# A change to a kernel

A Trainium2 kernel in raw Bass. Each change is traced through the code before it is run; then its result is given, and at the end why.

## The inputs

From the reference program:

~~~python
kernel_name = 'mk_gnn_preln_d4_gnn_r32_91e867'
~~~

The reference program's inputs, by name, type and shape:

~~~text
x: float32 [3125, 96]
src: int32 [100000]
dst: int32 [100000]
edge_attr_32: float32 [100000, 32]
edge_attr_96: float32 [100000, 96]
L1_gnn_W1: float32 [96, 96]
L1_gnn_b1: float32 [96]
L1_gnn_W2: float32 [96, 96]
L1_gnn_b2: float32 [96]
L1_gnn_W3: float32 [96, 96]
L1_gnn_b3: float32 [96]
L2_gnn_W1: float32 [96, 96]
L2_gnn_b1: float32 [96]
L2_gnn_W2: float32 [96, 96]
L2_gnn_b2: float32 [96]
L3_gnn_mW1: float32 [128, 96]
L3_gnn_mb1: float32 [96]
L3_gnn_mW2: float32 [96, 96]
L3_gnn_mb2: float32 [96]
L3_gnn_gW1: float32 [128, 96]
L3_gnn_gb1: float32 [96]
L3_gnn_gW2: float32 [96, 1]
L3_gnn_gb2: float32 [1]
L3_gnn_uW1: float32 [192, 96]
L3_gnn_ub1: float32 [96]
L3_gnn_uW2: float32 [96, 96]
L3_gnn_ub2: float32 [96]
L3_gnn_ln_g: float32 [96]
L3_gnn_ln_b: float32 [96]
~~~

## The kernel

This version passes the check below. Parts that the changes do not touch are left out, as marked.

~~~python
import concourse.bass as bass
from concourse import mybir
from contextlib import ExitStack
N = 3125
D = 96
DE = 32
E = 100000
NP = 125
NT = N // NP
EP = 128
GT = 8
NG = 98
# ... lines 13 to 15 left out
CW = N + 3
BANK = 512
# ... lines 18 to 25 left out
SPAN = 64
RING = 7
LAG = 2
WIDE = 3
KEPT = 6
SLOTS = 3
STEPS = 8191
WIN = 20
NW = -(-N // WIN)
# ... lines 35 to 39 left out
GROUPS = [(m, min(4, NT - m)) for m in range(0, NT, 4)]
# ... lines 41 to 55 left out
        self.engine, self.sem, self.count = engine, sem, 0
# ... lines 57 to 85 left out
    def sb(self, name, shape, dt):
        return self.ctx.enter_context(self.nc.sbuf_tensor(f"{self.stage}_{name}", shape, dt))
    def ps(self, name, shape, dt):
        return self.ctx.enter_context(self.nc.psum_tensor(f"{self.stage}_{name}", shape, dt))
    def sem(self, name):
        return self.ctx.enter_context(self.nc.semaphore(f"{self.stage}_{name}"))
def count_edges(nc, g, x, src, dst, dst_groups):
    with ExitStack() as ctx:
# ... lines 94 to 117 left out
        before = low[:, 2600:2728]
# ... lines 119 to 121 left out
        first = low[:NG, 2800:2800 + NW]
        last = low[:NG, 3000:3000 + NW]
# ... lines 124 to 129 left out
        sums = m.ps("sums", [128, WB, BANK], F32)
# ... lines 131 to 135 left out
        parts = m.sem("parts"); turned = m.sem("turned"); spans = m.sem("spans"); rows = m.sem("rows")
# ... lines 137 to 187 left out
        def _(act):
            def empty(w, b, wide, end):
                act.wait_ge(used, end + 2)
                to = g["counts"][0:NP, :].rearrange("p (h w) -> p h w", w=CW)[:, :, bass.ds(w * WIN, wide)]
# ... lines 192 to 205 left out
        def _(dve):
# ... lines 207 to 213 left out
            wide = [NG, NW, GT]
# ... lines 215 to 277 left out
            at, tile, band, upto, turn = (dve.alloc_register(k) for k in ("at", "tile", "band", "upto", "turn"))
# ... lines 279 to 311 left out
        def _(pe):
# ... lines 313 to 317 left out
            for a, (w0, n) in enumerate(part_w):
                nc.tensor.transpose(wins_ps[0:n, 256 * a:256 * a + NG], lo_part[:, w0:w0 + n], ident[0:NG, 0:NG])
                end = nc.tensor.transpose(wins_ps[0:n, 256 * a + 128:256 * a + 128 + NG], hi_part[:, w0:w0 + n],
# ... lines 321 to 333 left out
            at, upto, turn = (pe.alloc_register(k) for k in ("at", "upto", "turn"))
# ... lines 335 to 360 left out
            for m0 in range(NT):
                for k in range(NT):
                    at = k * CW + m0 * NP
                    end = nc.tensor.matmul(table_ps[:, m0:m0 + 1], g["counts"][0:NP, at:at + 128], ones[:, :],
                                           start=(k == 0), stop=(k == NT - 1))
            end.then_inc(degrees, 1)
def power_iterations(nc, g):
    with ExitStack() as ctx:
        m = Memory(nc, ctx, "hop")
        counts, x, h, t, s, indeg = (g[k] for k in ("counts", "x", "h", "t", "s", "indeg"))
        half = [g["work"][0:NP, NT * 2 * D * i:NT * 2 * D * (i + 1)].rearrange("p (t d) -> p t d", t=NT)
# ... lines 372 to 379 left out
        sums = m.ps("sums", [128, 8, BANK], F32)
# ... lines 381 to 387 left out
        def _(act):
# ... lines 389 to 391 left out
            def highs(seen, to):
                for q, (m0, n) in enumerate(GROUPS):
                    act.wait_ge(value, seen + (q + 1))
                    nc.scalar.activation(half[to][:, m0:m0 + n, 0:D], t[:, m0:m0 + n, :],
                                         ACT.Copy).then_inc(high, 1)
# ... lines 397 to 406 left out
        def _(dve):
# ... lines 408 to 419 left out
            for q, (m0, n) in enumerate(GROUPS):
                dve.wait_ge(high, q + 1)
                nc.vector.tensor_tensor(half[0][:, m0:m0 + n, D:2 * D], t[:, m0:m0 + n, :],
                                        half[0][:, m0:m0 + n, 0:D], ALU.subtract).then_inc(split, 1)
# ... lines 424 to 437 left out
            def hop(done, to):
                for q, (m0, n) in enumerate(GROUPS):
# ... lines 440 to 447 left out
                    nc.vector.tensor_tensor(v, v, h[:, m0:m0 + n, :], ALU.add).then_inc(value, 1)
                    dve.wait_ge(high, done + (q + 1 + ngr))
                    nc.vector.tensor_tensor(half[to][:, m0:m0 + n, D:2 * D], v, half[to][:, m0:m0 + n, 0:D],
                                            ALU.subtract).then_inc(split, 1)
# ... lines 452 to 456 left out
            for q, (m0, n) in enumerate(GROUPS):
                g0 = 4 * ((q + 1) % 2)
                v, to = t[:, m0:m0 + n, :], x[:, m0:m0 + n, :]
# ... lines 460 to 468 left out
        def _(pe):
            pe.wait_ge(set_up, 1)
            for m0 in range(NT):
                for k in range(NT):
                    last = nc.tensor.matmul(sums[:, 7, m0:m0 + 1], counts[0:NP, k * CW + m0 * NP:k * CW + m0 * NP + 128],
                                            ones[:, :], start=(k == 0), stop=(k == NT - 1))
            last.then_inc(degrees, 1)
            def hop(done, frm):
                for q, (m0, n) in enumerate(GROUPS):
                    g0 = 4 * ((q + frm) % 2)
                    pe.wait_ge(drained, done + (q + 1))
                    for i in range(n):
                        for k in range(NT):
                            if q == 0 and i == 0 and k % 4 == 0:
                                pe.wait_ge(split, done + (k // 4 + 1))
                            at = k * CW + (m0 + i) * NP
                            last = nc.tensor.matmul(sums[:, g0 + i, 0:2 * D], counts[0:NP, at:at + 128],
                                                    half[frm][:, k, :], start=(k == 0), stop=(k == NT - 1))
                    last.then_inc(summed, 1)
# ... lines 488 to 492 left out
def transpose_counts(nc, g, stage):
    with ExitStack() as ctx:
# ... lines 495 to 504 left out
        def _(dve):
            nc.vector.tensor_copy(ident[:, :], g["ident"][0:NP, 0:NP]).then_inc(made, 1)
            for c, (a, b, n) in enumerate(chunks):
                dve.wait_ge(full, c + 1)
                got = near[0:NP, c % 4, 0:512].rearrange("p (n w) -> p n w", w=128)[:, 0:n, 0:NP]
                if a is None:
                    for i in range(n):
                        last = nc.vector.tensor_copy(counts[:, b + i, (b + i) * NP:(b + i + 1) * NP], got[:, i, :])
                else:
                    last = nc.vector.tensor_copy(counts[:, b:b + n, a * NP:(a + 1) * NP], got)
                last.then_inc(near_out, 1)
        @block.scalar
        def _(act):
            for c, (a, b, n) in enumerate(chunks):
                if a is not None:
                    act.wait_ge(full, c + 1)
                    got = far[0:NP, c % 4, 0:512].rearrange("p (n w) -> p n w", w=128)[:, 0:n, 0:NP]
                    to = counts[:, a, b * NP:(b + n) * NP].rearrange("p (n w) -> p n w", w=NP)
                    nc.scalar.activation(to, got, ACT.Copy).then_inc(far_out, 1)
        @block.tensor
        def _(pe):
            pe.wait_ge(made, 1)
            for c, (a, b, n) in enumerate(chunks):
# ... lines 528 to 532 left out
                for i in range(n):
                    at = 128 * i
                    if a is None:
                        last = nc.tensor.transpose(near[0:NP, c % 4, at:at + NP],
                                                   counts[:, b + i, (b + i) * NP:(b + i + 1) * NP], ident[:, :])
                    else:
                        nc.tensor.transpose(near[0:NP, c % 4, at:at + NP],
                                            counts[:, a, (b + i) * NP:(b + i + 1) * NP], ident[:, :])
                        last = nc.tensor.transpose(far[0:NP, c % 4, at:at + NP],
                                                   counts[:, b + i, a * NP:(a + 1) * NP], ident[:, :])
                last.then_inc(full, 1)
def convolutions(nc, g, weights, biases):
    with ExitStack() as ctx:
        m = Memory(nc, ctx, "conv")
        counts, x, h, t, s, indeg = (g[k] for k in ("counts", "x", "h", "t", "s", "indeg"))
        parts = g["work"][0:NP, 0:NT * 3 * D].bitcast(BF16).rearrange("p (t d) -> p t d", t=NT)
# ... lines 549 to 551 left out
        sums = m.ps("sums", [128, 8, BANK], F32)
# ... lines 553 to 557 left out
        value = m.sem("value"); first = m.sem("first"); rest = m.sem("rest"); second = m.sem("second")
        split = m.sem("split"); summed = m.sem("summed"); drained = m.sem("drained"); passed = m.sem("passed")
# ... lines 560 to 562 left out
        def _(sp):
            for i in range(3):
                sp.dma_start(w_sb[:, i, :], weights[i]).then_inc(w_loaded[i], 16)
                sp.dma_start(b_sb[:, i, :], biases[i].unsqueeze(0).to_broadcast([NP, D])).then_inc(b_loaded[i], 16)
            rows = g["h_rows"].rearrange("(t p) d -> p t d", p=NP)
            for q, (m0, n) in enumerate(GROUPS):
                sp.wait_ge(normal, q + 1)
                sp.dma_start(rows[:, m0:m0 + n, :], h[:, m0:m0 + n, :]).then_inc(g["h_stored"], 16)
        @block.scalar
        def _(act):
            def split_parts(k, m0, n):
                act.wait_ge(value, k + 1)
                nc.scalar.activation(parts[:, m0:m0 + n, 0:D], t[:, m0:m0 + n, :], ACT.Copy).then_inc(first, 1)
                act.wait_ge(rest, k + 1)
                nc.scalar.activation(parts[:, m0:m0 + n, D:2 * D], h[:, m0:m0 + n, :], ACT.Copy).then_inc(second, 1)
            act.wait_ge(root_asked, 1)
            nc.scalar.activation(s[:, 2, :], s[:, 1, :], ACT.Sqrt).then_inc(root_done, 1)
            for c in range(3):
                for q, (m0, n) in enumerate(GROUPS):
                    k = c * ngr + q
                    act.wait_ge(turned, k + 1)
                    nc.scalar.activation(hT[:, q % 2, 0:n * NP].rearrange("p (n w) -> p n w", w=NP),
                                         sums[0:D, q % 2, 0:n * 128].rearrange("p (n w) -> p n w", w=128)[:, :, 0:NP],
                                         ACT.Copy).then_inc(turned_out, 1)
# ... lines 587 to 593 left out
        def _(dve):
# ... lines 595 to 598 left out
            for c in range(3):
                for q, (m0, n) in enumerate(GROUPS):
# ... lines 601 to 605 left out
                    dve.wait_ge(first, k + 1)
                    nc.vector.tensor_tensor(h[:, m0:m0 + n, :], t[:, m0:m0 + n, :], parts[:, m0:m0 + n, 0:D],
                                            ALU.subtract).then_inc(rest, 1)
                    dve.wait_ge(second, k + 1)
                    nc.vector.tensor_tensor(parts[:, m0:m0 + n, 2 * D:3 * D], h[:, m0:m0 + n, :],
                                            parts[:, m0:m0 + n, D:2 * D], ALU.subtract).then_inc(split, 1)
                dve.wait_ge(b_loaded[c], 16)
                for q, (m0, n) in enumerate(GROUPS):
# ... lines 614 to 624 left out
                    else:
                        to = x[:, m0:m0 + n, :]
                        link(nc.vector.tensor_tensor(to, to, v, ALU.add))
                        normalize_relu(nc, link, root_asked, root_done, dve, to, v, t[:, m0:m0 + n, :],
# ... lines 629 to 631 left out
        def _(pe):
            for c in range(3):
                pe.wait_ge(w_loaded[c], 16)
                def mix(q):
# ... lines 636 to 639 left out
                    for i in range(GROUPS[q][1]):
                        last = nc.tensor.matmul(sums[0:NP, 2 + q % 2, i * 128:i * 128 + D],
                                                hT[:, q % 2, i * NP:(i + 1) * NP], w_sb[:, c, :],
                                                start=True, stop=True)
                    last.then_inc(mixed, 1)
                if c:
                    pe.wait_ge(drained, c * ngr)
                for q, (m0, n) in enumerate(GROUPS):
# ... lines 648 to 652 left out
                    for i in range(n):
                        last = nc.tensor.transpose(sums[0:D, q % 2, i * 128:i * 128 + NP], h[:, m0 + i, :],
                                                   g["ident"][0:NP, 0:NP])
                    last.then_inc(turned, 1)
# ... lines 657 to 659 left out
                for q, (m0, n) in enumerate(GROUPS):
# ... lines 661 to 665 left out
                    for i in range(n):
                        for j in range(NT):
                            if q == 0 and i == 0 and j % 4 == 0:
                                pe.wait_ge(split, c * ngr + j // 4 + 1)
                            at = j * CW + (m0 + i) * NP
                            last = nc.tensor.matmul(sums[:, 4 * (q % 2) + i, 0:3 * D], counts[0:NP, at:at + 128],
                                                    parts[:, j, :], start=(j == 0), stop=(j == NT - 1))
                    last.then_inc(summed, 1)
def group_steps(nc, g, of, group):
    _, (begin, end, base) = nc.values_load_multi_w_load_instructions(
        g["steps"][0:1, group * 4:group * 4 + 3], engines=[of], min_val=0, max_val=NG * (N // SPAN + 1),
        skip_runtime_bounds_check_because="the table is made on the chip from node numbers up to N")
    return begin & STEPS, end & STEPS, base
def picked_tiles(group):
    first = group // 2 * WIDE
    return [(first, GT - 1)] if group % 2 == 0 else [(first + 1, GT - 2), (first + 2, GT - 1)]
def message_layer(nc, g, src_rows, dst, edges, w1, b1, w2, b2):
    with ExitStack() as ctx:
# ... lines 684 to 689 left out
        rows = m.sb("rows", [EP, RING, GT, D], F32)
        edge = m.sb("edge", [EP, RING, GT, D], F32)
        onehot = m.sb("onehot", [EP, LAG, GT, SPAN], F32)
        pick = m.sb("pick", [NP, WIDE, NT, EP], BF16)
        parts = m.sb("parts", [NP, NT, 3 * D], BF16)
        src_row = m.sb("src_row", [NP, 2, WIDE * EP], I32)
# ... lines 696 to 702 left out
        hid = m.sb("hid", [D, 2, 4 * NP], F32)
        sums = m.ps("sums", [128, 8, BANK], F32)
        total = [sums[0:D, b, 0:SPAN] for b in range(LAG)]
        got_rows = [sums[:, 2 + i, 0:3 * D] for i in range(WIDE)]
        wide = [sums[0:NP, b, 0:WIDE * EP] for b in (6, 7)]
        loaded = m.sem("loaded"); made = m.sem("made"); chain = m.sem("chain")
        turned = m.sem("turned"); turned_out = m.sem("turned_out")
        rows_ready = [m.sem(f"rows_ready{r}") for r in range(RING)]
        edge_ready = [m.sem(f"edge_ready{r}") for r in range(RING)]
        added = m.sem("added"); sent = m.sem("sent"); rows_free = m.sem("rows_free"); all_summed = m.sem("all_summed")
        numbered = m.sem("numbered"); row_loaded = [m.sem(f"row_loaded{i}") for i in range(2)]
        widened = m.sem("widened"); rounded = m.sem("rounded"); rest = m.sem("rest"); split = m.sem("split")
        picked = m.sem("picked"); gathered = m.sem("gathered"); placed = m.sem("placed")
        onehot_ready = m.sem("onehot_ready"); step_summed = m.sem("step_summed"); step_added = m.sem("step_added")
# ... lines 717 to 722 stand in the diff
            def load_row(c):
                if c >= 2:
# ... lines 725 to 730 stand in the diff
            sp.dma_start(w1_sb[:, :], w1).then_inc(loaded, 16)
            sp.dma_start(w2_sb[:, :], w2).then_inc(loaded, 16)
            sp.dma_start(b1_sb[:, :], b1.unsqueeze(1)).then_inc(loaded, 16)
            sp.dma_start(b2_sb[:, :], b2.unsqueeze(0).to_broadcast([NP, D])).then_inc(loaded, 16)
            for group in range(NG):
                r = group % RING
                if group >= RING:
# ... lines 738 to 746 stand in the diff
                           allow_small_or_imprecise_dtypes=True).then_inc(numbered, 1)
            nc.gpsimd.iota(iota[:, :], [[1, N + SPAN]], base=0, channel_multiplier=0,
                           allow_small_or_imprecise_dtypes=True).then_inc(made, 1)
            nc.gpsimd.memset(aggT[:, N:N + SPAN], 0.0).then_inc(made, 1)
            pool.wait_ge(g["h_stored"], 16 * len(GROUPS))
            for group in range(NG):
                r = group % RING
                if group >= RING:
                    pool.wait_ge(rows_free, group - RING + 1)
                for k in range(GT - len(picked_tiles(group))):
# ... lines 757 to 760 left out
                    ).then_inc(rows_ready[r], 16)
        @block.scalar
        def _(act):
            def widen(c):
                act.wait_ge(row_loaded[c % 2], 16 * (c // 2 + 1))
                if c >= 2:
                    act.wait_ge(picked, WIDE * (c - 1))
                nc.scalar.activation(wide[c % 2], src_row[:, c % 2, :], ACT.Copy).then_inc(widened, 1)
            nc.scalar.activation(parts[:, :, 0:D], h[:, :, :], ACT.Copy).then_inc(rounded, 1)
            widen(0)
            act.wait_ge(rest, 1)
            nc.scalar.activation(parts[:, :, D:2 * D], t[:, :, :], ACT.Copy).then_inc(rounded, 1)
            for q, (m0, n) in enumerate(GROUPS):
                act.wait_ge(turned, q + 1)
                nc.scalar.activation(aggT[:, m0 * NP:(m0 + n) * NP].rearrange("p (n w) -> p n w", w=NP),
                                     sums[0:D, 4 + q % 2, 0:n * 128].rearrange("p (n w) -> p n w", w=128)[:, :, 0:NP],
                                     ACT.Copy).then_inc(turned_out, 1)
            act.wait_ge(turned_out, len(GROUPS))
            widen(1)
            for group in range(NG):
                r = group % RING
                act.wait_ge(added, group + 1)
# ... lines 783 to 787 left out
            for q, (m0, n) in enumerate(GROUPS):
# ... lines 789 to 791 left out
                nc.scalar.activation(hid[:, q % 2, 0:n * NP], sums[0:D, 2 + q % 2, 0:n * NP], ACT.Relu,
# ... lines 793 to 796 left out
        def _(dve):
            link = Chain(dve, chain)
            def make_picks(group):
                c = group // 2
                dve.wait_ge(widened, c + 1)
# ... lines 802 to 807 stand in the diff
                                            ALU.is_equal).then_inc(picked, 1)
            def take_rows(group):
                for i, k in picked_tiles(group):
                    dve.wait_ge(gathered, i + 1)
                    nc.vector.reduce_sum(rows[:, group % RING, k, :],
                                         got_rows[i % WIDE].rearrange("p (a d) -> p d a", d=D), AX
                                         ).then_inc(placed, 1)
            dve.wait_ge(rounded, 1)
            nc.vector.tensor_tensor(t[:, :, :], h[:, :, :], parts[:, :, 0:D], ALU.subtract).then_inc(rest, 1)
            dve.wait_ge(numbered, 1)
            make_picks(0)
            dve.wait_ge(rounded, 2)
            nc.vector.tensor_tensor(parts[:, :, 2 * D:3 * D], t[:, :, :], parts[:, :, D:2 * D],
                                    ALU.subtract).then_inc(split, 1)
# ... lines 822 to 826 left out
            def add_edges(group):
                turn, r = divmod(group, RING)
                dve.wait_ge(edge_ready[r], 16 * (turn + 1))
                by_dma = sum(GT - len(picked_tiles(i)) for i in range(r, group + 1, RING))
                dve.wait_ge(rows_ready[r], 16 * by_dma)
                dve.wait_ge(placed, picked_tiles(group)[-1][0] + 1)
                nc.vector.tensor_tensor(rows[:, r, :, :], rows[:, r, :, :], edge[:, r, :, :],
                                        ALU.add).then_inc(added, 1)
            def add_total(slot, nth):
                to = aggT[:, bass.ds(within(nc, dve.snap(stretch[slot]), N), SPAN)]
# ... lines 837 to 839 left out
                nc.vector.tensor_tensor(to, to, total[slot], ALU.add).then_inc(step_added, 1)
            def make_onehots(group):
                slot = group % LAG
                begin, end, base = group_steps(nc, g, mybir.EngineType.DVE, group)
                with dve.Fori(begin, end) as step:
# ... lines 845 to 850 left out
                    nc.vector.tensor_tensor(onehot[:, slot, :, :], nodes, targets,
# ... lines 852 to 854 left out
                return end
# ... lines 856 to 871 left out
            for q, (m0, n) in enumerate(GROUPS):
# ... lines 873 to 875 left out
                nc.vector.tensor_tensor(v, got, b2_sb[:, :].unsqueeze(1).to_broadcast([NP, n, D]),
                                        ALU.add).then_inc(mixed_out, 1)
                dve.wait_ge(mixed_out, q + 1)
                link(nc.vector.scalar_tensor_tensor(out=v, in0=v, scalar=0.0, in1=h[:, m0:m0 + n, :],
                                                    op0=ALU.max, op1=ALU.add))
                link(nc.vector.tensor_tensor(x[:, m0:m0 + n, :], x[:, m0:m0 + n, :], v, ALU.add))
            normalize_relu(nc, link, root_asked, root_done, dve, x[:, :, :], h[:, :, :], t[:, :, :], s, 1)
        @block.tensor
        def _(pe):
            pe.sem_inc(step_summed, 1)
            pe.sem_inc(step_added, 1)
            for q, (m0, n) in enumerate(GROUPS):
                if q >= 2:
                    pe.wait_ge(turned_out, q - 1)
                for i in range(n):
                    last = nc.tensor.transpose(sums[0:D, 4 + q % 2, i * 128:i * 128 + NP], h[:, m0 + i, :],
                                               g["ident"][0:NP, 0:NP])
                last.then_inc(turned, 1)
            def gather_rows(group):
                for i, k in picked_tiles(group):
                    pe.wait_ge(picked, i + 1)
                    if i >= WIDE:
                        pe.wait_ge(placed, i - WIDE + 1)
                    for j in range(NT):
                        last = nc.tensor.matmul(got_rows[i % WIDE], pick[:, i % WIDE, j, :], parts[:, j, :],
                                                start=(j == 0), stop=(j == NT - 1))
                    last.then_inc(gathered, 1)
            pe.wait_ge(turned_out, len(GROUPS))
            pe.wait_ge(split, 1)
            gather_rows(0)
            gather_rows(1)
            for group in range(NG):
                begin, end, _ = group_steps(nc, g, mybir.EngineType.PE, group)
                pe.wait_ge(sent, group + 1)
                with pe.Fori(begin, end) as step:
                    pe.wait_ge(step_added, step + 2)
                    pe.wait_ge(onehot_ready, step + 1)
                    for k in range(GT):
                        last = nc.tensor.matmul(total[group % LAG], rows[:, group % RING, k, :],
                                                onehot[:, group % LAG, k, :],
                                                start=(k == 0), stop=(k == GT - 1))
                    last.then_inc(step_summed, 1)
# ... lines 918 to 920 left out
            for q, (m0, n) in enumerate(GROUPS):
# ... lines 922 to 928 left out
                for i in range(n):
                    last = nc.tensor.matmul(sums[0:NP, 4 + q % 2, i * 128:i * 128 + D],
                                            hid[:, q % 2, i * NP:(i + 1) * NP], w2_sb[:, :], start=True, stop=True)
                last.then_inc(mixed, 1)
def gated_layer(nc, g, src, dst, edges_T, mw1, mb1, mw2, mb2, gw1, gb1, gw2, gb2, uw1, ub1, uw2, ub2, ln_g, ln_b, out):
    with ExitStack() as ctx:
# ... lines 935 to 940 left out
        rows = m.sb("rows", [EP, RING, GT, 2 * D], F32)
        onehot = m.sb("onehot", [EP, LAG, GT, SPAN], F32)
        table = nc.dram_tensor("first_rows", [N, 2 * D], F32, kind="Internal").ap()
        edge = m.sb("edge", [4 * DE, SLOTS, 2, EP], F32)
        passed = m.sb("passed", [EP, KEPT, GT, D + 1], F32)
        gated = m.sb("gated", [EP, 2, GT, D], F32)
        gate = m.sb("gate", [EP, 3, GT], F32)
        aggT = m.sb("aggT", [D + 1, N + SPAN], F32)
        first = m.sb("first", [NP, 2, 4, 2 * D], F32)
        hT = m.sb("hT", [D, N], F32)
        wh = m.sb("wh", [D, 2 * D], F32)
        we = m.sb("we", [4 * DE, 4 * 2 * D], F32)
# ... lines 953 to 958 left out
        ub1_sb = m.sb("ub1", [D, 1], F32)
        uw2_sb = m.sb("uw2", [D, D], F32)
        ub2_sb = m.sb("ub2", [NP, D], F32)
        scale_sb = m.sb("scale", [NP, D], F32)
# ... lines 963 to 970 stand in the diff
        hT_ready = m.sem("hT_ready"); hT_out = m.sem("hT_out")
        first_ready = m.sem("first_ready"); first_out = m.sem("first_out")
# ... lines 973 to 979 stand in the diff
        onehot_made = m.sem("onehot_made"); onehot_ready = m.sem("onehot_ready")
        step_summed = m.sem("step_summed"); step_added = m.sem("step_added"); all_summed = m.sem("all_summed")
        joined = m.sem("joined"); joined_out = m.sem("joined_out"); biased = m.sem("biased")
        hidden = m.sem("hidden"); mixed = m.sem("mixed")
# ... lines 984 to 987 left out
        def _(sp):
# ... lines 989 to 997 left out
            for to, frm in loads:
                sp.dma_start(to, frm).then_inc(loaded, 16)
            assert len(loads) + 8 == LOADS
            sp.wait_ge(cleared, 1)
            for k in range(4):
                at = 2 * D * k
                sp.dma_start(we[DE * k:DE * (k + 1), at:at + D], mw1[D:D + DE, :]).then_inc(loaded, 16)
                sp.dma_start(we[DE * k:DE * (k + 1), at + D:at + 2 * D], gw1[D:D + DE, :]).then_inc(loaded, 16)
# ... lines 1006 to 1013 stand in the diff
                sp.dma_start(tiles[:, m0:m0 + n, :], first[:, q % 2, 0:n, :]).then_inc(first_stored[q % 2], 16)
# ... lines 1015 to 1020 stand in the diff
            sp.wait_ge(stored, 16 * len(CHUNKS))
        @block.gpsimd
        def _(pool):
            nc.gpsimd.memset(we[:, :], 0.0).then_inc(cleared, 1)
# ... lines 1025 to 1028 left out
            pool.wait_ge(loaded, 16 * LOADS)
            for i in range(2):
                pool.wait_ge(first_stored[i], 16 * ((len(GROUPS) + 1 - i) // 2))
            for group in range(NG):
# ... lines 1033 to 1039 stand in the diff
                        in_offset=bass.IndirectOffsetOnAxis(ap=src_i[:, at:at + 1], axis=0),
                    ).then_inc(rows_ready[r], 16)
            wide = [NP, NT, D]
            nc.gpsimd.tensor_tensor(t[:, :, :], h[:, :, :], ub2_sb[:, :].unsqueeze(1).to_broadcast(wide),
                                    ALU.add).then_inc(biased, 1)
            nc.gpsimd.tensor_tensor(x[:, :, :], x[:, :, :], shift_sb[:, :].unsqueeze(1).to_broadcast(wide),
# ... lines 1046 to 1051 stand in the diff
            nc.scalar.activation(joint[:, :], sums[0:D + 1, 7, 0:D], ACT.Copy).then_inc(joined_out, 1)
            for q, (m0, n) in enumerate(GROUPS):
                act.wait_ge(hT_ready, q + 1)
# ... lines 1055 to 1060 stand in the diff
                if group >= 2:
                    act.wait_ge(gate_sum, group - 1)
                nc.scalar.activation(gated[:, group % 2, :, :], r[:, :, D:2 * D], ACT.Gelu).then_inc(gate_in, 1)
                if group >= KEPT:
# ... lines 1065 to 1070 left out
            for turn in range(NG + 1):
                if turn < NG:
                    activate(turn)
                if turn:
                    open_gates(turn - 1)
            for q, (m0, n) in enumerate(GROUPS):
# ... lines 1077 to 1079 left out
                nc.scalar.activation(hid[:, q % 2, 0:n * NP], sums[0:D, q % 2, 0:n * NP], ACT.Gelu,
# ... lines 1081 to 1083 left out
        @block.vector
        def _(dve):
            link = Chain(dve, chain)
            dve.wait_ge(loaded, 16 * LOADS)
# ... lines 1088 to 1094 stand in the diff
                got = sums[0:NP, 2 + 2 * (q % 2):4 + 2 * (q % 2), :].rearrange("p b (a d) -> p (b a) d", d=256)
# ... lines 1096 to 1109 stand in the diff
                nc.vector.tensor_tensor(values, values, gw2_sb[:, :].unsqueeze(1).to_broadcast([EP, GT, D]),
                                        ALU.mult).then_inc(weighed, 1)
                dve.wait_ge(weighed, group + 1)
                nc.vector.reduce_sum(gate[:, group % 3, :], values, AX).then_inc(gate_sum, 1)
            def add_total(slot, nth):
                to = aggT[:, bass.ds(within(nc, dve.snap(stretch[slot]), N), SPAN)]
# ... lines 1116 to 1118 left out
                nc.vector.scalar_tensor_tensor(out=to, in0=total[slot], scalar=0.5, in1=to,
                                               op0=ALU.mult, op1=ALU.add).then_inc(step_added, 1)
            def make_onehots(group):
                slot = group % LAG
                dve.wait_ge(gate_out, group + 1)
                begin, end, base = group_steps(nc, g, mybir.EngineType.DVE, group)
                with dve.Fori(begin, end) as step:
# ... lines 1126 to 1132 left out
                    hot = onehot[:, slot, :, :]
                    nc.vector.tensor_tensor(hot, nodes, targets, ALU.is_equal).then_inc(onehot_made, 1)
                    dve.wait_ge(onehot_made, step + 1)
                    nc.vector.scalar_tensor_tensor(out=hot, in0=open_by, scalar=1.0, in1=hot,
                                                   op0=ALU.add, op1=ALU.mult).then_inc(onehot_ready, 1)
                dve.sem_inc(group_done, 1)
                return end
# ... lines 1140 to 1146 left out
            for turn in range(NG + 2):
                if turn < NG:
                    add_edges(turn)
                if 0 < turn <= NG:
                    sum_gates(turn - 1)
                if turn > 1:
                    steps = make_onehots(turn - 2)
# ... lines 1154 to 1161 left out
            for q, (m0, n) in enumerate(GROUPS):
# ... lines 1163 to 1165 left out
                nc.vector.tensor_tensor(v, got, v, ALU.add).then_inc(mixed_out, 1)
                dve.wait_ge(mixed_out, q + 1)
                link(nc.vector.reduce_sum(total_of[:, m0:m0 + n], v, AX))
                link(nc.vector.scalar_tensor_tensor(out=d, in0=spread(total_of[:, m0:m0 + n], D), scalar=-1.0 / D,
                                                    in1=v, op0=ALU.mult, op1=ALU.add))
                link(nc.vector.tensor_tensor(sq, d, d, ALU.mult))
                link(nc.vector.reduce_sum(var[:, m0:m0 + n], sq, AX))
            link(nc.vector.tensor_scalar(var, var, 1.0 / D, EPS, ALU.mult, ALU.add))
            inverse_root(nc, link, root_asked, root_done, dve, var, root, inv, tmp, 1)
            for m0, m1 in CHUNKS:
                d, wide = h[:, m0:m1, :], [NP, m1 - m0, D]
                link(nc.vector.tensor_tensor(d, d, spread(inv[:, m0:m1], D), ALU.mult))
                link(nc.vector.tensor_tensor(d, d, scale_sb[:, :].unsqueeze(1).to_broadcast(wide), ALU.mult))
                nc.vector.tensor_tensor(x[:, m0:m1, :], x[:, m0:m1, :], d, ALU.add).then_inc(written, 1)
        @block.tensor
        def _(pe):
# ... lines 1182 to 1187 left out
            def first_rows(q):
                m0, n = GROUPS[q]
                pe.wait_ge(hT_out, q + 1)
                if q >= 2:
                    pe.wait_ge(first_out, q - 1)
                for i in range(n):
                    last = nc.tensor.matmul(sums[0:NP, 2 + 2 * (q % 2) + i // 2, 256 * (i % 2):256 * (i % 2) + 2 * D],
                                            hT[:, (m0 + i) * NP:(m0 + i + 1) * NP], wh[:, :], start=True, stop=True)
                last.then_inc(first_ready, 1)
            for q, (m0, n) in enumerate(GROUPS):
                if q >= 2:
                    pe.wait_ge(hT_out, q - 1)
                for i in range(n):
                    last = nc.tensor.transpose(sums[0:D, q % 2, i * 128:i * 128 + NP], h[:, m0 + i, :],
                                               g["ident"][0:NP, 0:NP])
                last.then_inc(hT_ready, 1)
                if q:
                    first_rows(q - 1)
            first_rows(len(GROUPS) - 1)
            pe.wait_ge(first_out, len(GROUPS))
            def mix_edges(group):
                pe.wait_ge(edge_ready[group % SLOTS], 16 * (group // SLOTS + 1))
                if group >= 2:
                    pe.wait_ge(added, group - 1)
                b, wide, split = 3 * (group % 2), 4 * 2 * D, BANK // 2
                for half, bank, to, frm, end in ((0, b, 0, 0, BANK), (0, b + 1, 0, BANK, wide),
# ... lines 1214 to 1219 stand in the diff
                pe.wait_ge(rows_used, group + 1)
                with pe.Fori(begin, end) as step:
                    pe.wait_ge(step_added, step + 2)
                    pe.wait_ge(onehot_ready, step + 1)
                    for k in range(GT):
                        last = nc.tensor.matmul(total[group % LAG], passed[:, group % KEPT, k, :],
# ... lines 1226 to 1231 stand in the diff
                    mix_edges(turn + 1)
                if turn > 1:
                    sum_messages(turn - 2)
            pe.wait_ge(all_summed, 1)
# ... lines 1236 to 1245 left out
            for q, (m0, n) in enumerate(GROUPS):
# ... lines 1247 to 1251 left out
                for i in range(n):
                    last = nc.tensor.matmul(sums[0:NP, 2 + q % 2, i * 128:i * 128 + D],
                                            hid[:, q % 2, i * NP:(i + 1) * NP], uw2_sb[:, :], start=True, stop=True)
                last.then_inc(mixed, 1)
def build(nc, x, src, src_rows, dst, dst_groups, weights, biases, edges_96, edges_32, l2, l3, out, probe=None):
    with ExitStack() as ctx:
# ... lines 1258 to 1261 left out
        g["s"] = m.sb("s", [NP, 5, NT], F32)
        g["ident"] = m.sb("ident", [128, 128], F32)
        g["steps"] = m.sb("steps", [1, NG * 4], I32)
# ... lines 1265 to 1270 stand in the diff
            g["work"] = m.sb("work", [128, 2 * NT * 2 * D], F16)
            g["work32"] = g["work"][:, :].bitcast(F32)
            g["indeg"] = m.sb("indeg", [NP, NT], F32)
            count_edges(nc, g, x, src, dst, dst_groups)
            if probe: probe(nc, g, 0)
            with nc.sbuf_tensor("dense_t", [NP, NT, D], F32) as t:
                g["t"] = t
                transpose_counts(nc, g, "turn")
# ... lines 1279 to 1290 left out
def kernel(**inputs):
# ... lines 1292 to 1298 left out
    arrays = {
        "x": np.asarray(inputs["x"]),
        "src": np.ascontiguousarray(src.reshape(ET, EP).T),
        "src_rows": np.concatenate([src.reshape(NG, GT, EP)[0::2, GT - 1:], src.reshape(NG, GT, EP)[1::2, GT - 2:]],
                                   axis=1).reshape(NG // 2, WIDE * EP),
# ... lines 1304 to 1313 left out
    t = {name: nc.dram_tensor(name, a.shape, mybir.dt.from_np(a.dtype), kind="ExternalInput").ap()
         for name, a in arrays.items()}
    out = nc.dram_tensor("out", (N, D), F32, kind="ExternalOutput").ap()
# ... lines 1317 to 1320 left out
~~~

## The check

Each version is built for the chip and then run in the instruction-level simulator with its race detector on. The run must end, and the outputs must be finite and agree with the reference within bounds. A version can fail by a data race, a semaphore race, a deadlock, NaN or inf, wrong values, a read of memory that it has not written, or a refusal by the build. The simulator fills memory that was never written with NaN and refuses most reads of bytes that still belong to an earlier tile.

## Change 1, to the kernel above

~~~diff
--- before.py
+++ after.py
@@ -717,6 +717,7 @@
         hidden = m.sem("hidden"); hidden_out = m.sem("hidden_out")
         mixed = m.sem("mixed"); mixed_out = m.sem("mixed_out")
         root_asked = m.sem("root_asked"); root_done = m.sem("root_done")
+        kept = m.sem("kept")
         block = ctx.enter_context(nc.Block())
         @block.sync
         def _(sp):
@@ -725,6 +726,10 @@
                     sp.wait_ge(widened, c - 1)
                 sp.dma_start(src_row[:, c % 2, :], src_rows[c, :].unsqueeze(0).to_broadcast([NP, WIDE * EP])
                              ).then_inc(row_loaded[c % 2], 16)
+            def keep_pick(c):
+                sp.wait_ge(picked, WIDE * (c + 1))
+                sp.dma_start(g["picks"][c, :, :], pick[:, WIDE - 1, :, :].rearrange("p t e -> p (t e)")
+                             ).then_inc(kept, 16)
             load_row(0)
             load_row(1)
             sp.dma_start(dst_i[:, :], dst).then_inc(loaded, 16)
@@ -738,9 +743,13 @@
                     sp.wait_ge(added, group - RING + 1)
                 sp.dma_start(edge[:, r, :, :].rearrange("p k d -> p (k d)"),
                              edges[group, :, :]).then_inc(edge_ready[r], 16)
-                c = group // 2 + 2
-                if group % 2 == 0 and c < NG // 2:
-                    load_row(c)
+                if group % 2 == 0 and group >= 4:
+                    load_row(group // 2)
+                if group % 2 == 0 and group >= RING - 1:
+                    keep_pick((group - RING + 1) // 2)
+            for c in range((NG - RING + 1) // 2, NG // 2):
+                keep_pick(c)
+            sp.wait_ge(kept, 16 * (NG // 2))
         @block.gpsimd
         def _(pool):
             nc.gpsimd.iota(node_no[:, :], [[NP, NT]], base=0, channel_multiplier=1,
@@ -802,6 +811,8 @@
                 for i, k in picked_tiles(group):
                     if i >= WIDE:
                         dve.wait_ge(gathered, i - WIDE + 1)
+                        if i % WIDE == WIDE - 1:
+                            dve.wait_ge(kept, 16 * c)
                     at = i % WIDE * EP
                     source = wide[c % 2][:, at:at + EP].unsqueeze(1).to_broadcast([NP, NT, EP])
                     nc.vector.tensor_tensor(pick[:, i % WIDE, :, :], source, spread(node_no[:, :], EP),
@@ -963,8 +974,11 @@
         shift_sb = m.sb("shift", [NP, D], F32)
         mw2T = m.sb("mw2T", [D, D + 1], F32)
         joint = m.sb("joint", [D + 1, D], F32)
-        hid = m.sb("hid", [D, 2, 4 * NP], F32)
+        hid = onehot[0:D, :, :, :].rearrange("p a k w -> p (a k w)")[:, 0:8 * NP].rearrange("p (a w) -> p a w", a=2)
         t = m.sb("t", [NP, NT, D], F32)
+        pick = m.sb("pick", [NP, 2, NT, EP], BF16)
+        parts = m.sb("parts", [NP, NT, 3, 2 * D], BF16)
+        rest = gated[0:NP, :, :, :].rearrange("p a k d -> p a (k d)").rearrange("p a (n d) -> p a n d", d=2 * D)
         sums = m.ps("sums", [128, 8, BANK], F32)
         total = [sums[0:D + 1, b, 0:SPAN] for b in (6, 7)]
         stored = m.sem("stored"); loaded = m.sem("loaded"); made = m.sem("made"); chain = m.sem("chain")
@@ -973,7 +987,9 @@
         first_stored = [m.sem(f"first_stored{i}") for i in range(2)]
         rows_ready = [m.sem(f"rows_ready{r}") for r in range(RING)]
         edge_ready = [m.sem(f"edge_ready{r}") for r in range(SLOTS)]
-        cleared = m.sem("cleared")
+        cleared = m.sem("cleared"); most_added = m.sem("most_added")
+        rounded = m.sem("rounded"); rested = m.sem("rested"); rounded_rest = m.sem("rounded_rest")
+        split = m.sem("split"); picked = [m.sem(f"picked{i}") for i in range(2)]
         edge_mixed = m.sem("edge_mixed"); added = m.sem("added"); rows_used = m.sem("rows_used")
         gate_in = m.sem("gate_in"); weighed = m.sem("weighed"); gate_sum = m.sem("gate_sum")
         gate_out = m.sem("gate_out"); group_done = m.sem("group_done")
@@ -1006,8 +1022,14 @@
             def load_edges(group):
                 to = edge[:, group % SLOTS, :, :].rearrange("p h e -> p (h e)")
                 sp.dma_start(to, edges_T[group, :, :]).then_inc(edge_ready[group % SLOTS], 16)
+            def load_pick(c):
+                if c >= 2:
+                    sp.wait_ge(edge_mixed, 2 * c - 2)
+                sp.dma_start(pick[:, c % 2, :, :].rearrange("p t e -> p (t e)"),
+                             g["picks"][c, :, :]).then_inc(picked[c % 2], 16)
             for group in range(SLOTS):
                 load_edges(group)
+            load_pick(0)
             tiles = table.rearrange("(t p) d -> p t d", p=NP)
             for q, (m0, n) in enumerate(GROUPS):
                 sp.wait_ge(first_out, q + 1)
@@ -1015,6 +1037,8 @@
             for group in range(SLOTS, NG):
                 sp.wait_ge(edge_mixed, group - SLOTS + 1)
                 load_edges(group)
+                if group % 2:
+                    load_pick(group // 2)
             for i, (m0, m1) in enumerate(CHUNKS):
                 sp.wait_ge(written, i + 1)
                 sp.dma_start(out.rearrange("(t p) d -> p t d", p=NP)[:, m0:m1, :], x[:, m0:m1, :]).then_inc(stored, 16)
@@ -1033,7 +1057,7 @@
                 r = group % RING
                 if group >= RING:
                     pool.wait_ge(rows_used, group - RING + 1)
-                for k in range(GT):
+                for k in range(GT - group % 2):
                     at = group * GT + k
                     nc.gpsimd.indirect_dma_start(
                         out=rows[:, r, k, :], out_offset=None, in_=table,
@@ -1046,6 +1070,16 @@
                                     ALU.add).then_inc(biased, 1)
         @block.scalar
         def _(act):
+            def round_first(q):
+                m0, n = GROUPS[q]
+                act.wait_ge(first_out, q + 1)
+                nc.scalar.activation(parts[:, m0:m0 + n, 0, :], first[:, q % 2, 0:n, :],
+                                     ACT.Copy).then_inc(rounded, 1)
+            def round_rest(q):
+                m0, n = GROUPS[q]
+                act.wait_ge(rested, q + 1)
+                nc.scalar.activation(parts[:, m0:m0 + n, 1, :], rest[:, q % 2, 0:n, :],
+                                     ACT.Copy).then_inc(rounded_rest, 1)
             act.wait_ge(joined, 1)
             nc.scalar.activation(mw2T[:, :], sums[0:D, 6, 0:D + 1], ACT.Copy).then_inc(joined_out, 1)
             act.wait_ge(joined, 2)
@@ -1055,6 +1089,13 @@
                 nc.scalar.activation(hT[:, m0 * NP:(m0 + n) * NP].rearrange("p (n w) -> p n w", w=NP),
                                      sums[0:D, q % 2, 0:n * 128].rearrange("p (n w) -> p n w", w=128)[:, :, 0:NP],
                                      ACT.Copy).then_inc(hT_out, 1)
+                if q:
+                    round_first(q - 1)
+                if q > 1:
+                    round_rest(q - 2)
+            round_first(len(GROUPS) - 1)
+            round_rest(len(GROUPS) - 2)
+            round_rest(len(GROUPS) - 1)
             def activate(group):
                 r = rows[:, group % RING, :, :]
                 act.wait_ge(added, group + 1)
@@ -1088,7 +1129,8 @@
             dve.wait_ge(made, 3)
             link(nc.vector.tensor_scalar(gb2_sb[:, :], gb2_sb[:, :], 0.5, None, ALU.mult))
             link(nc.vector.tensor_copy(dst_f[:, :], dst_i[:, :]))
-            for q, (m0, n) in enumerate(GROUPS):
+            def bias_first(q):
+                m0, n = GROUPS[q]
                 dve.wait_ge(first_ready, q + 1)
                 if q >= 2:
                     dve.wait_ge(first_stored[q % 2], 16 * (q // 2))
@@ -1096,14 +1138,41 @@
                 nc.vector.tensor_tensor(first[:, q % 2, 0:n, :], got[:, 0:n, 0:2 * D],
                                         b1_sb[:, :].unsqueeze(1).to_broadcast([NP, n, 2 * D]),
                                         ALU.add).then_inc(first_out, 1)
+            def take_rest(q):
+                m0, n = GROUPS[q]
+                dve.wait_ge(rounded, q + 1)
+                nc.vector.tensor_tensor(rest[:, q % 2, 0:n, :], first[:, q % 2, 0:n, :], parts[:, m0:m0 + n, 0, :],
+                                        ALU.subtract).then_inc(rested, 1)
+            def take_last(q):
+                m0, n = GROUPS[q]
+                dve.wait_ge(rounded_rest, q + 1)
+                nc.vector.tensor_tensor(parts[:, m0:m0 + n, 2, :], rest[:, q % 2, 0:n, :], parts[:, m0:m0 + n, 1, :],
+                                        ALU.subtract).then_inc(split, 1)
+            for q in range(len(GROUPS)):
+                bias_first(q)
+                if q:
+                    take_rest(q - 1)
+                if q > 1:
+                    take_last(q - 2)
+            take_rest(len(GROUPS) - 1)
+            take_last(len(GROUPS) - 2)
+            take_last(len(GROUPS) - 1)
             def add_edges(group):
                 turn, r = divmod(group, RING)
-                dve.wait_ge(rows_ready[r], 16 * GT * (turn + 1))
+                by_dma = sum(GT - i % 2 for i in range(r, group + 1, RING))
+                dve.wait_ge(rows_ready[r], 16 * by_dma)
                 dve.wait_ge(edge_mixed, group + 1)
                 to = rows[:, r, :, :].rearrange("p k d -> p (k d)")
                 b = 3 * (group % 2)
                 products = sums[:, b:b + 3, :].rearrange("p b w -> p (b w)")
-                nc.vector.tensor_tensor(to, to, products, ALU.add).then_inc(added, 1)
+                if group % 2 == 0:
+                    nc.vector.tensor_tensor(to, to, products, ALU.add).then_inc(added, 1)
+                else:
+                    own = (GT - 1) * 2 * D
+                    nc.vector.tensor_tensor(to[:, 0:own], to[:, 0:own], products[:, 0:own],
+                                            ALU.add).then_inc(most_added, 1)
+                    dve.wait_ge(most_added, group // 2 + 1)
+                    nc.vector.tensor_copy(to[:, own:], products[:, own:GT * 2 * D]).then_inc(added, 1)
             def sum_gates(group):
                 values = gated[:, group % 2, :, :]
                 dve.wait_ge(gate_in, group + 1)
@@ -1214,6 +1283,13 @@
                                                  (1, b + 1, split, 0, split), (1, b + 2, 0, split, wide)):
                     last = nc.tensor.matmul(sums[:, bank, to:to + end - frm], edge[:, group % SLOTS, half, :],
                                             we[:, frm:end], start=True, stop=True)
+                if group % 2:
+                    c, own = group // 2, BANK - 2 * D
+                    pe.wait_ge(picked[c % 2], 16 * (c // 2 + 1))
+                    for j in range(NT):
+                        for i in range(3):
+                            last = nc.tensor.matmul(sums[:, b + 2, own:BANK], pick[:, c % 2, j, :], parts[:, j, i, :],
+                                                    start=False, stop=(j == NT - 1 and i == 2))
                 last.then_inc(edge_mixed, 1)
             def sum_messages(group):
                 begin, end, _ = group_steps(nc, g, mybir.EngineType.PE, group)
@@ -1226,6 +1302,7 @@
                                                 onehot[:, group % LAG, k, :],
                                                 start=(k == 0), stop=(k == GT - 1))
                     last.then_inc(step_summed, 1)
+            pe.wait_ge(split, len(GROUPS))
             mix_edges(0)
             for turn in range(NG + 2):
                 if turn + 1 < NG:
@@ -1265,6 +1342,7 @@
         g["src_i"] = m.sb("src_i", [EP, ET], I32)
         g["h_rows"] = nc.dram_tensor("h_rows", [N, D], F32, kind="Internal").ap()
         g["h_stored"] = m.sem("h_stored")
+        g["picks"] = nc.dram_tensor("picks", [NG // 2, NP, NT * EP], BF16, kind="Internal").ap()
         with ExitStack() as dense:
             m = Memory(nc, dense, "dense")
             g["counts"] = m.sb("counts", [128, NT * CW], F16)
~~~

### Trace

1. Hunks in order.
 - Message layer: new semaphore `kept`.
 - SP: new `keep_pick(c)` stores slot 2 of `pick` to DRAM `g["picks"][c]`.
 - SP loop: `load_row` moves from c = group//2+2 to c = group//2, with `keep_pick` interleaved, a tail loop and a final wait.
 - DVE `make_picks`: an extra wait on `kept`.
 - Gated layer: `hid` becomes a view of `onehot`; new `pick`, new `parts`, and `rest` as a view of `gated`. New semaphores are `most_added`, `rounded`, `rested`, `rounded_rest`, `split` and `picked[2]`.
 - SP: `load_pick`. Pool: 7 gathers for odd groups.
 - ACT: `round_first`, `round_rest`. DVE: three-part split of `first`; `add_edges` cut in two for odd groups.
 - PE: 75 bf16 matmuls into bank b+2, and a wait on `split`.
 - build: DRAM tensor `picks`.

2. Which tile is stored? For odd groups `picked_tiles` gives (first+1, 6), (first+2, 7) with first = 3c. Slot WIDE-1 = 2 therefore holds tile 7 of group 2c+1. The gated layer skips k = 7 for odd groups. For group 1 that is c = 0; for group 97, c = 48, and NG//2 = 49 rows exist. The shapes agree: [125, 25*128] bf16 on both sides.

3. Can `kept` be met by mixed increments? `keep_pick(c)` waits for `picked` 3(c+1). The third pick of c sits behind `dve.wait_ge(kept, 16 * c)`, which needs stores 0..c-1 complete. So store c is never in flight with store c-1. That wait also covers the overwrite of slot 2 while the DMA reads it, and `gathered` covers the PE reader.

4. Are all rows and picks handled? Rows 0 and 1 load up front; even groups 4..96 load c = 2..48. Keeps: group 6 gives c = 0, group 96 gives c = 45, and the tail range(46, 49) gives 46, 47, 48. The final wait is 16*49. Complete.

5. Does the later `load_row` or the blocking `keep_pick` deadlock? SP at even group g has waited for `added` g-6. Row g/2 then waits for `widened` g/2-1, meaning row g/2-2 was consumed; that row was loaded at SP group g-4. `keep_pick((g-6)/2)` waits for the picks of group g-5, whose row was loaded at SP group g-6 and whose edges are already issued.
 In the other direction, `make_picks(2c+1)` needs store c-1, issued at SP group 2c+4, after `added` 2c-2. A DVE that makes picks two groups ahead has added at least 2c-1 groups by then; three ahead still gives 2c-2. At SP group 2c+4 `load_row(c+2)` comes first and needs `widened` c+1, which `make_picks(2c)` already needed. The DVE and ACT loop lines that fix the lookahead are left out. The printed `gather_rows(0)`, `gather_rows(1)` before the PE loop are consistent with two ahead. No cycle appears in the printed lines.

6. Gated prologue, first trips. ACT: hT 0; hT 1, `round_first(0)`; hT 2, `round_first(1)`, `round_rest(0)`. DVE: bias 0; bias 1, rest 0; bias 2, rest 1, last 0. Bias q needs `first_rows(q)`, issued after transpose q+1, which waits for `hT_out` q; `first_rows(q)` itself waits for `hT_out` q+1. Both ACT copies precede `round_first(q-1)`. `round_rest(q-2)` needs `rested` q-1, made in DVE trip q-1. `take_last(q-2)` needs that ACT step of trip q, which depends on no later DVE work. The last trip, 6, drains through three tail calls on each engine. No circular wait.

7. Are the two-slot buffers overwritten early? `first[q%2]` is rewritten by bias q. ACT's read of q-2 was awaited by `take_rest(q-2)` through `rounded`, and the store by `first_stored`. `take_rest(q-2)` itself is earlier on VectorE's strict FIFO. `rest[q%2]` is rewritten by `take_rest(q)` in trip q+1, while `take_last(q-2)` ran in trip q after `rounded_rest` q-1. Reads precede later writes on that queue, and each cross-engine reader is awaited.

8. `rest` aliasing `gated`: 8*96 = 768 = 4*192 elements per slot. ACT's first `gated` write waits for `added` 1; that DVE add waits for `edge_mixed` 1, and PE gives that only after `pe.wait_ge(split, len(GROUPS))`. All `rest` reads are finished.

9. `hid` aliasing `onehot`: 2*8*64 = 1024 elements, 1000 used, on 96 of 128 partitions. `hid` is written by ACT near the end, after PE's output-stage matmuls, which follow `pe.wait_ge(all_summed, 1)`. PE's onehot reads are earlier in its in-order matmul stream, and DVE's writes feed those reads.

10. Written bits in bank b+2. The last edge matmul, (1, b+2, 0, 256, 768), covers columns 0..511 with `start=True`, setting every bit on all 128 partitions. The pick matmuls then write columns 320..511 with `start=False`. As the Trainium skill page on PSUM states, a matmul without first_mm adds where the bit is set, and last_mm has no effect, so the earlier `stop=True` does not close anything. Tile 7 occupies 7*192 = 1344 = 2*512+320: the right columns. No other start in bank b+2 intervenes; odd groups use banks 3-5 and totals use 6, 7.

11. Operands: K = 125, 128 stationary columns, 192 moving columns, both bf16. The one-hot is exact, and three bf16 parts carry about 24 bits of `first`, so precision holds. `first` already includes the bias, as the gathered table does.

12. `load_pick(c)`: c = 0 before the stores, c = 1 at group 3, c = 48 at group 97. It waits for `edge_mixed` 2c-2, which covers group 2c-3, the prior user of the slot. PE mix 5 needs pick 2, issued at SP group 5 after `edge_mixed` 3. Semaphore values 16*(c//2+1) have one load in flight per semaphore. The DRAM bytes are ordered by SP's own `kept` wait.

13. `add_edges` on odd groups. Slot 0 sees groups 0, 7, 14: 8, 15, 23 gathers, matching the pool's count. The 1344-column add increments `most_added`; group//2+1 is its ordinal. Tile 7 is then copied from PSUM and increments `added`. Has the old tile 7 reader finished? DVE waited for `rows_ready`, and those gathers sit behind the pool's `rows_used`. `rows` tile 7 is not read before that copy.

14. Names: inside `mix_edges`, `split` is a local integer, 256; the semaphore is used only outside it, so no clash.

15. Space, gated stage, bytes per partition. Printed: rows 43008, onehot 4096, edge 3072, passed 18624, gated 6144, gate 96, aggT 12756, first 6144, hT 12500, wh 768, we 3072, t 9600, pick 12800, parts 28800, small ones about 2300: about 163,800. Left-out or partly unseen buffers (iota, dst copies, weights, x, h, src_i and so on) plausibly add about 46,700, near 210,500 against about 212,992. The exact total cannot be formed because the declarations are left out. Moving `hid` and `rest` onto other buffers is what keeps it under, on this estimate.

16. No ordering, counting or value fault is found. The riskiest new access is the accumulation into bank b+2, closed by the full-width `start=True` matmul before it and by `edge_mixed` after it. What remains open is the space margin and the unseen lookahead. The forecast is a pass.

Verdict before the run: it passes the check (chance of passing: 77 in 100).

### Result

The version failed with a data race.

~~~text
RaceCondition: Single-core race (core 0)
WRITE(gate_first) without proper synchronization with prior op READ(gate_first) which is DVE instruction #3088, but this WRITE is only synchronized with DVE instructions through #3086.
Prior Instruction I-30984 : DVE TensorTensor wait:S[gate_rounded]>=1 out=[dt.float32@gate_gated_set:[[1536, 125], [1, 768]]] in=[dt.float32@gate_first_set:[[1536, 125], [1, 768]], dt.bfloat16@gate_parts_set:[[14400, 125], [576, 4], [1, 192]]] op=AluOpType.subtract  update:S[gate_rested]++1
Current Instruction I-30987 : DVE TensorTensor wait:S[gate_first_stored0]>=16 out=[dt.float32@gate_first_set:[[1536, 125], [1, 768]]] in=[dt.float32@gate_sums_set+1024:[[4096, 125], [256, 4], [1, 192]], dt.float32@gate_b1_set:[[192, 125], [0, 4], [1, 192]]] op=AluOpType.add  update:S[gate_first_out]++1
~~~

## Trying a fix

The message names two VectorE instructions. I-30984, DVE #3088, reads `gate_first` and waits for `gate_rounded` 1: `take_rest(0)`. I-30987 writes the same 768 elements and waits for `gate_first_stored0` 16: `bias_first(2)`. The write is ordered only through DVE #3086. In trip 1 `take_rest(0)` reads slot 0; trip 2 rewrites it, waiting for `first_ready` and the store, neither of which follows that read. Step 7 relied on VectorE's queue order, which does not satisfy this race detector. The added `take_rest` call set it off. A repair can wait for `rested` q-1 inside `bias_first(q)`, where the overwrite happens. The same slip stands in `rest`: `take_rest(q)` rewrites the slot that `take_last(q-2)` reads, so it needs `split` q-1.

~~~diff
--- before.py
+++ after.py
@@ -1135,4 +1135,5 @@
                 if q >= 2:
                     dve.wait_ge(first_stored[q % 2], 16 * (q // 2))
+                    dve.wait_ge(rested, q - 1)
                 got = sums[0:NP, 2 + 2 * (q % 2):4 + 2 * (q % 2), :].rearrange("p b (a d) -> p (b a) d", d=256)
                 nc.vector.tensor_tensor(first[:, q % 2, 0:n, :], got[:, 0:n, 0:2 * D],
@@ -1141,4 +1142,6 @@
             def take_rest(q):
                 m0, n = GROUPS[q]
+                if q >= 2:
+                    dve.wait_ge(split, q - 1)
                 dve.wait_ge(rounded, q + 1)
                 nc.vector.tensor_tensor(rest[:, q % 2, 0:n, :], first[:, q % 2, 0:n, :], parts[:, m0:m0 + n, 0, :],
~~~

`rested` reaches q-1 when `take_rest(q-2)` completes, and `split` reaches q-1 when `take_last(q-2)` completes. Both were issued earlier on VectorE, so neither wait can form a cycle, and no space or increment is added. The other readers are already awaited through `rounded`, `rounded_rest` and `first_stored`. The risk is a later fault not yet reached: the `start=False` accumulation after `stop=True`, the split `add_edges`, or the `hid` view of `onehot`. A pass is likely. Chance of passing: 84 in 100.

The patched version stopped with an error in the simulator.

~~~text
RuntimeError: I-36961: start=False matmul into gate_sums outside an open accumulation group in that PSUM bank (none started, already stopped, or the data belongs to another group): missing start=True?
~~~

### A second try, on top of the first

The first try's cause held as far as the run shows: the race on `gate_first` is not reported, and a second fault that it hid now shows. I-36961 is a `start=False` matmul into `gate_sums`. The only ones added are the pick matmuls in `mix_edges`. Before them, the edge matmul for bank b+2 runs with `start=True, stop=True`, so its group is already stopped when the first pick arrives. Step 10 argued from the chip's written bits; the simulator also follows groups. A repair can open a group and leave it open until the 75th pick's `stop=True`. For odd groups the edge matmul is cut at column 320: columns 0 to 319 stay closed, and 320 to 511, `we` columns 576 to 767, open the group over exactly the picks' columns.

~~~diff
--- before.py
+++ after.py
@@ -1284,9 +1284,12 @@
                 b, wide, split = 3 * (group % 2), 4 * 2 * D, BANK // 2
                 for half, bank, to, frm, end in ((0, b, 0, 0, BANK), (0, b + 1, 0, BANK, wide),
-                                                 (1, b + 1, split, 0, split), (1, b + 2, 0, split, wide)):
+                                                 (1, b + 1, split, 0, split),
+                                                 (1, b + 2, 0, split, wide - 2 * D * (group % 2))):
                     last = nc.tensor.matmul(sums[:, bank, to:to + end - frm], edge[:, group % SLOTS, half, :],
                                             we[:, frm:end], start=True, stop=True)
                 if group % 2:
                     c, own = group // 2, BANK - 2 * D
+                    nc.tensor.matmul(sums[:, b + 2, own:BANK], edge[:, group % SLOTS, 1, :],
+                                     we[:, wide - 2 * D:wide], start=True, stop=False)
                     pe.wait_ge(picked[c % 2], 16 * (c // 2 + 1))
                     for j in range(NT):
~~~

The new matmul opens the group in bank b+2, every pick adds to the same 192 columns, and the last pick stops it before `edge_mixed` is raised. Its `start=True` clears bits, not the data in columns 0 to 319, just as bank b+1 already holds two halves. Semaphore counts and space are unchanged. What remains is a later fault in the odd branch of `add_edges` or the `hid` view, neither of which shows one in the printed lines. Chance of passing: 85 in 100.

The patched version passed the check.

Both reported faults are gone in the patched version, which was not run on a chip. The wait on `rested` cures the reported race. The wait on `split` was not tested alone, so its need is not proven. The cut edge matmul satisfies the simulator's group rule with one more matmul per odd group; the chip's written bits allowed the sum already, so this part of the patch answers the check only. The printed lines show no other place to mend.

## Why change 1 failed

The race message sets the first rule: even between two instructions of VectorE, a write after a read needs a wait or an explicit drain that orders it. Before the change the printed lines show no VectorE reader of `first`.

For a chip, the Trainium skill's VectorE page measures a stale same-engine read after a write, and its TensorE page gives VectorE's queue as strict FIFO. Neither settles write after read, so harm on a chip is neither shown nor ruled out.

The second rule is the simulator's: a `start=False` matmul without `skip_group_check=True` needs a group that is still open. Before the change no printed matmul added into bank b+2.

The trace in hindsight. Step 7 reached the exact place and closed it wrongly: "`take_rest(q-2)` itself is earlier on VectorE's strict FIFO", and again for `rest`: "Reads precede later writes on that queue". `take_rest` increments `rested`, whose only printed waiter is ACT's `round_rest`; `take_last` increments `split`, whose only printed waiter in that stage is PE. VectorE waits on its own semaphore elsewhere, as in `dve.wait_ge(most_added, group // 2 + 1)`. What step 7 says of ACT's reader and `rounded` is right.

Step 10's column arithmetic and its account of the chip's bits hold, but "the earlier `stop=True` does not close anything" is false in the simulator, as the second run showed. Step 16 named this accumulation as the riskiest access, yet took the full-width `start=True` matmul as sufficient. Its "No ordering, counting or value fault is found" falls with step 7, and its forecast of a pass falls with both steps.

To carry over. When a change adds a reader on VectorE to a buffer that VectorE later rewrites in raw code, look for a wait or an explicit drain that orders the rewrite after that reader; the strict FIFO queue does not satisfy this race detector. When it adds `start=False` matmuls without `skip_group_check=True`, check that a `start=True` matmul has opened the group that they add to and that nothing has stopped it before them, even where the written bits on the chip would allow the sum.
